# A change to a kernel

A Trainium2 kernel in raw Bass. Each change is traced through the code before it is run; then its result is given, and at the end why.

## The inputs

From the reference program:

~~~python
kernel_name = 'mk_adj_ffn_d1_adj_256_90e4c5'
~~~

The reference program's inputs, by name, type and shape:

~~~text
x: float32 [4096, 256]
adj: float32 [4096, 4096]
L0_gnn_W: float32 [256, 256]
L0_gnn_a: float32 [512]
L0_ffn_Wr: float32 [256, 8]
L0_ffn_br: float32 [8]
L0_ffn_ln_g: float32 [8, 256]
L0_ffn_ln_b: float32 [8, 256]
L0_ffn_W1: float32 [8, 256, 1024]
L0_ffn_b1: float32 [8, 1024]
L0_ffn_W2: float32 [8, 1024, 256]
L0_ffn_b2: float32 [8, 256]
~~~

## The kernel

This version passes the check below. Parts that the changes do not touch are left out, as marked.

~~~python
from contextlib import ExitStack
import concourse.bass as bass
from concourse import mybir
ALU = mybir.AluOpType
ACT = mybir.ActivationFunctionType
F32 = mybir.dt.float32
F16 = mybir.dt.float16
BF16 = mybir.dt.bfloat16
U32 = mybir.dt.uint32
I32 = mybir.dt.int32
P = 128
SLOPE = 0.2
LN_EPS = 1e-5
MASKED = 1.0e15
LOSCALE = 1024.0
DUMP = 256
PSCALE = 1024.0
def build(nc, x, adj, gnn_w, gnn_a, w_r, b_r, ln_g, ln_b, w1, b1, w2, b2, out):
    N, D = x.shape
    E = w_r.shape[1]
    HID = w1.shape[2]
    T = N // P
    KD = D // P
    HC = HID // P
    G = 4
    GJ = T // G
    GW = GJ * P
    HALF = N // 2
    S = 2
    R = S * P
    REGION = N + R
    ROW = D + 4
    RB = 4
    NBATCH = T // RB
    RING = 2 * RB
    XRING = 6
    CHUNKS = 4
    CW = KD * HID // 2
    GS = G - 1
    TS = GS * GJ
    XC = 8
    TC = T // XC
    NB = 2 * N // R
    FT = NB + E - 1
    NSEG = 2 * E
    XR = 4
    assert D == 256 and HID == 1024 and E == 8 and CW == 1024 and T % 4 == 0 and NB % XR == 0
    rows_dram = nc.dram_tensor("rows_dram", [E * REGION, ROW], F32, kind="Internal").ap()
    wsplit_dram = nc.dram_tensor("wsplit_dram", [E * CHUNKS, P, 2 * CW], F16, kind="Internal").ap()
# ... lines 50 to 54 left out
    with ExitStack() as ctx:
        def sb(name, shape, dt, stack=ctx):
            return stack.enter_context(nc.sbuf_tensor(name, shape, dt))
        def sem(name):
            return ctx.enter_context(nc.semaphore(name))
        def row_like(buffer, start, width):
            return buffer[:, start:start + width]
        tp = [ctx.enter_context(nc.psum_tensor(f"tp{u}", [P, GW], F32)) for u in range(2)]
        acc = [ctx.enter_context(nc.psum_tensor(f"acc{u}", [P, 2 * D], F32)) for u in range(2)]
        xt_ps = ctx.enter_context(nc.psum_tensor("xt_ps", [P, 512], F32))
        rt_ps = ctx.enter_context(nc.psum_tensor("rt_ps", [P, 512], F32))
        x1 = [sb(f"x1_{r}", [P, D], F32) for r in range(XRING)]
        ident = sb("ident", [P, P], F32)
        count = sb("count", [P, E], F32)
        iota_e = sb("iota_e", [P, E], F32)
        iota_e1 = sb("iota_e1", [P, E], F32)
        table_e = sb("table_e", [1, FT], I32)
        table_row = sb("table_row", [1, FT], I32)
        tail_row = sb("tail_row", [1, E], I32)
        b2_rep = sb("b2_rep", [P, E * D], F32)
        g_cols = sb("g_cols", [P, E, KD], F32)
        b_cols = sb("b_cols", [P, E, KD], F32)
# ... lines 77 to 82 left out
        sc = [sb(f"sc{u}", [P, N], F32, front) for u in range(2)]
        wh = sb("wh", [P, TS, 2, D], F16, front)
        wh32 = sb("wh32", [P, GJ, D], F32, front)
        pt_hi = [sb(f"pt_hi{g}", [P, GW], F16, front) for g in range(GS)]
# ... lines 87 to 147 left out
        w_sb = sb("w_sb", [P, E * CHUNKS * 2 * CW], F16, ffn_stack)
# ... lines 149 to 233 left out
        s_wr = sem("w_ready_in_order")
        s_b2 = sem("b2_loaded")
        s_xs = [sem(f"xs_loaded{r}") for r in range(XR)]
        s_wt = sem("ffn_gate_done")
# ... lines 238 to 252 left out
        def chain(eng, sem_, base):
            n = [0]
            def link(ins):
                n[0] += 1
                ins.then_inc(sem_, 1)
                eng.wait_ge(sem_, base + n[0])
            return link, n
        X1 = 4
        TOP = 4
        def halves(t):
            return S if not isinstance(t, int) or t < NB else 1
        def total(t, each):
            return each * S * t if not isinstance(t, int) or t <= NB else each * (S * NB + t - NB)
        def after(o, k, more):
            return XR * o + k + more, (k + more) % XR, o + (k + more) // XR
        def tiles(eng, body):
            for t in range(XR):
                body(t // XR, t % XR)
            with eng.Fori(1, NB // XR - 1) as o:
                for k in range(XR):
                    body(o, k)
            for t in range(NB - XR, FT):
                body(t // XR, t % XR)
        def apart(eng):
            eng.sem_inc(s_apart, 1)
        def within(i, first, last):
            return not isinstance(i, int) or first <= i <= last
        TO = T // 2
        def chunks(chunk):
            for c in range(XC + 1):
                chunk(c, c * TC)
        def in_batch(b):
            return 0 <= b < NBATCH
        def x_tile(i):
            return x_early[:, i, :] if i < T // 2 else x_rest[:, i - T // 2, :]
        @block.sync
        def _(sp):
# ... lines 290 to 297 left out
            def load_adj(i, h):
                sp.dma_start(adj_sb[:, h * HALF:(h + 1) * HALF], adj_tiles[i, :, h * HALF:(h + 1) * HALF]).then_inc(s_adj[h], 16)
            def load_w(e, q):
                src = w1_view[e, q] if q < 2 else w2_view[e, q - 2]
                dst = wf[q]
                if q >= 2:
                    dst = dst.rearrange("p (c d) -> p c d", d=D)
                sp.dma_start(dst, src).then_inc(s_wf[q], 16)
            def store_w(j):
                sp.wait_ge(s_wsp, j + 1)
                sp.dma_start(wsplit_dram[j], wsp[j % CHUNKS][:, :]).then_inc(s_wst[j % CHUNKS], 16)
# ... lines 309 to 316 left out
            def store_x1(n):
                sp.wait_ge(s_x1, X1 * n + 3)
                sp.dma_start(out_view[:, n, :], x1[n % XRING][:, :]).then_inc(s_out, 16)
            def load_x1(n):
                if n >= XRING:
                    sp.wait_ge(s_row, n - XRING + 1)
                    sp.wait_ge(s_out, 16 * (n - XRING + 2))
                sp.dma_start(x1[n % XRING][:, :], x_view[:, n, :]).then_inc(s_xr[n % XRING], 16)
            def tile_step(i):
                e, q = i // CHUNKS, i % CHUNKS
                if i >= CHUNKS:
                    store_x1(i - CHUNKS)
                if i + 1 < T:
                    for h in range(2):
                        sp.wait_ge(s_mk[h], i + 1)
                        load_adj(i + 1, h)
                if i >= 3:
                    store_w(i - 3)
                load_w(e, q)
                load_x1(i)
# ... lines 337 to 340 left out
            for i in range(T):
                tile_step(i)
                if i == CHUNKS:
                    sp.dma_start(b2_rep[:, :], b2.rearrange("(o e) d -> o (e d)", o=1).broadcast_to([P, E * D])).then_inc(s_b2, 16)
            for j in range(T - 3, T):
                store_w(j)
            def load_chunk(j):
                sp.dma_start(w_sb[:, j * 2 * CW:(j + 1) * 2 * CW], wsplit_dram[j]).then_inc(s_we[j // CHUNKS], 16)
# ... lines 349 to 378 left out
        def _(pool):
            pool.memset(ident[:, :], 0.0).then_inc(s_ps, 1)
            pool.memset(tri[:, :], 1.0).then_inc(s_ps, 1)
            pool.memset(half_neg[:, :], -0.5).then_inc(s_ps, 1)
# ... lines 383 to 385 left out
            pool.wait_ge(s_ps, 6)
            pool.affine_select(out=ident[:, :], in_=ident[:, :], compare_op=ALU.not_equal, fill=1.0, base=0,
                               pattern=[[-1, P]], channel_multiplier=1).then_inc(s_pc, 1)
            pool.affine_select(out=tri[:, :], in_=tri[:, :], compare_op=ALU.is_gt, fill=0.0, base=0,
# ... lines 390 to 392 left out
            pool.iota(iota_e[:, :], [[1, E]], base=0, channel_multiplier=0,
                      allow_small_or_imprecise_dtypes=True).then_inc(s_pc, 1)
            pool.iota(iota_e1[:, :], [[1, E]], base=1, channel_multiplier=0,
                      allow_small_or_imprecise_dtypes=True).then_inc(s_pc, 1)
            pool.iota(count[:, :], [[REGION, E]], base=0, channel_multiplier=0,
                      allow_small_or_imprecise_dtypes=True).then_inc(s_pc, 1)
            pool.iota(iota_t[:, :], [[1, FT]], base=0, channel_multiplier=0,
                      allow_small_or_imprecise_dtypes=True).then_inc(s_pc, 1)
            pool.iota(dest[:, :], [[P, T]], base=0, channel_multiplier=1,
                      allow_small_or_imprecise_dtypes=True).then_inc(s_pc, 1)
            for c in range(XC):
                cols = slice(c * TC, (c + 1) * TC)
# ... lines 405 to 408 left out
            def cast_w(e, q):
                if e > 0:
                    pool.wait_ge(s_wst[q], 16 * e)
                src = w1_view[e, q] if q < 2 else w2_view[e, q - 2]
                dst = wsp[q][:, 0:CW]
                if q >= 2:
                    dst = dst.rearrange("p (c d) -> p c d", d=D)
                pool.dma_start(dst, src).then_inc(s_wc[q], 16)
            def w_rest(e, q):
                pool.wait_ge(s_wf[q], 16 * e + 16)
                pool.wait_ge(s_wc[q], 16 * e + 16)
                pool.tensor_tensor(wf[q], wf[q], wsp[q][:, 0:CW], ALU.subtract).then_inc(s_wp, 1)
# ... lines 421 to 429 left out
                pool.tensor_tensor(mr[:, :], m[:, :, 0], r[:, 0:RB], ALU.mult).then_inc(s_mr, 1)
                pool.tensor_tensor(gs[:, :], va[:, 0:RB], r[:, 0:RB], ALU.mult).then_inc(s_mr, 1)
                pool.wait_ge(s_mr, 2 * b + 1)
                pool.tensor_scalar(nb[b % 2][:, :], mr[:, :], -1.0, 0.0, ALU.mult, ALU.add).then_inc(s_nb, 1)
                pool.wait_ge(s_mr, 2 * b + 2)
                pool.tensor_tensor(g2[b % 2][:, :], gs[:, :], r[:, RB:2 * RB], ALU.mult).then_inc(s_g2, 1)
            def gates(b):
                at = RB * (b % 2)
                row = rows[:, at:at + RB, :]
                pool.wait_ge(s_ge, b + 1)
                pool.tensor_scalar(both[:, :], exp_gap[:, :], 1.0, 1.0, ALU.mult, ALU.add).then_inc(s_gt, 1)
                pool.tensor_copy(row[:, :, D], dest[:, RB * b:RB * b + RB]).then_inc(s_meta, 1)
                pool.wait_ge(s_gt, 4 * b + 1)
                pool.tensor_tensor(first[:, :], both[:, :], neg_one[:, :], ALU.pow).then_inc(s_gt, 1)
                pool.wait_ge(s_top2, TOP * b + 3)
                pool.tensor_scalar(row[:, :, D + 3], idxf[:, :, 0], 1.0, 1.0, ALU.mult, ALU.add).then_inc(s_meta, 1)
                pool.wait_ge(s_gt, 4 * b + 2)
                pool.tensor_tensor(row[:, :, D + 1], exp_gap[:, :], first[:, :], ALU.mult).then_inc(s_gt, 1)
                pool.wait_ge(s_gt, 4 * b + 3)
                pool.tensor_tensor(row[:, :, D + 2], first[:, :], row[:, :, D + 1], ALU.subtract).then_inc(s_gt, 1)
            def scatter_rows(b, k):
                pool.wait_ge(s_slot, b + 1)
                pool.wait_ge(s_meta, 2 * b + 2)
                pool.wait_ge(s_gt, 4 * b + 4)
                for c in range(2):
                    pool.indirect_dma_start(
                        out=rows_dram[:, :], out_offset=bass.IndirectOffsetOnAxis(ap=slot[b % 2][:, k, c:c + 1], axis=0),
                        in_=rows[:, RB * (b % 2) + k, :], in_offset=None).then_inc(s_sc[RB * (b % 2) + k], 16)
            def attend(i):
                b, q = (i - 1) // RB - 2, (i - 1) % RB
                if in_batch(b):
                    if q == 0:
                        gates(b)
                    scatter_rows(b, q)
                if i + 1 < T:
                    w_rest((i + 1) // CHUNKS, (i + 1) % CHUNKS)
                if i % RB == 0 and in_batch(i // RB - 1):
                    row_scales(i // RB - 1)
                if i + 2 < T:
                    cast_w((i + 2) // CHUNKS, (i + 2) % CHUNKS)
            cast_w(0, 0)
            cast_w(0, 1)
            w_rest(0, 0)
            for i in range(T + RB + 1):
                attend(i)
            gates(NBATCH - 1)
            for k in range(RB):
                scatter_rows(NBATCH - 1, k)
            for r in range(RING):
                pool.wait_ge(s_sc[r], 32 * T // RING)
            for q in range(CHUNKS):
                pool.wait_ge(s_wst[q], 16 * E)
            pool.wait_ge(s_av, G * T)
            pool.wait_ge(s_tab, 1)
            pool.iota(dump[:, :], [[P, S]], base=N, channel_multiplier=1,
                      allow_small_or_imprecise_dtypes=True).then_inc(s_du, 1)
            pool.wait_ge(s_du, 1)
            def index(t, r, o):
                e = pool.value_load(table_e[0:1, bass.ds(t, 1)], min_val=0, max_val=E - 1)
                pool.wait_ge(s_xs[r], 16 * o + 16)
                apart(pool)
                ns = halves(t)
                for s in range(ns):
                    pool.tensor_scalar(dz[:, s:s + 1], xs[r][:, s, D + 3:D + 4], 0.0, dump[:, s:s + 1], ALU.is_equal,
                                       ALU.mult).then_inc(s_dz, 1)
                pool.tensor_copy(expert[:, :], iota_e1[:, bass.ds(e, 1)]).then_inc(s_ex, 1)
                pool.wait_ge(s_dz, total(t + 1, 1))
                apart(pool)
                for s in range(ns):
                    pool.tensor_scalar(yidx[r][:, s:s + 1], xs[r][:, s, D:D + 1], 1.0, dz[:, s:s + 1], ALU.mult,
                                       ALU.add).then_inc(s_yi, 1)
                pool.wait_ge(s_ex, t + 1)
                apart(pool)
                for s in range(ns):
                    pool.tensor_scalar(dw[:, s:s + 1], xs[r][:, s, D + 3:D + 4], expert[:, 0:1],
                                       xs[r][:, s, D + 2:D + 3], ALU.is_equal, ALU.mult).then_inc(s_dw, 1)
                pool.wait_ge(s_dw, total(t + 1, 1))
                apart(pool)
                pool.tensor_tensor(weight[r][:, 0:ns], xs[r][:, 0:ns, D + 1], dw[:, 0:ns], ALU.add).then_inc(s_wt, 1)
            def scatter_y(t, r):
                pool.wait_ge(s_yi, total(t + 1, 1))
                pool.wait_ge(s_y, t + 1)
                if within(t, 1, FT):
                    pool.wait_ge(s_ysc, total(t, 16))
                apart(pool)
                for s in range(halves(t)):
                    pool.indirect_dma_start(
                        out=out[:, :], out_offset=bass.IndirectOffsetOnAxis(ap=yidx[r][:, s:s + 1], axis=0),
                        in_=y_sb[r % 2][:, s, :], in_offset=None, compute_op=ALU.add).then_inc(s_ysc, 16)
            def ffn(o, k):
                if within(XR * o + k, 0, FT - 3):
                    index(*after(o, k, 2))
                scatter_y(XR * o + k, k)
            index(0, 0, 0)
            index(1, 1, 0)
            pool.wait_ge(s_out, 16 * (T + 1))
            tiles(pool, ffn)
        @block.tensor
        def _(pe):
            pe.wait_ge(s_pc, 8)
            def project_t(i, k4):
                u = k4 % 2
                pe.wait_ge(s_xn, i + 1)
                if within(i, 2, T):
                    pe.wait_ge(s_xnt, i - 1)
                for k in range(KD):
                    m = pe.transpose(tp[u][:, k * P:(k + 1) * P], xn4[k4][:, k * P:(k + 1) * P], ident[:, :])
                m.then_inc(s_xnt_ps, 1)
            def project(i, u):
                pe.wait_ge(s_xnt, i + 1)
                if within(i, 2, T):
                    pe.wait_ge(s_whl, i - 1)
                    pe.wait_ge(s_tr, 2 * i - 2)
                for k in range(KD):
                    pe.matmul(tp[u][:, 512:512 + D + 2], xnt[u][:, k * P:(k + 1) * P], wcat[:, k, :],
                              start=(k == 0), stop=(k == KD - 1))
                for k in range(KD):
                    m = pe.matmul(acc[u][:, 0:P], wa_rep[:, k, :], xnt[u][:, k * P:(k + 1) * P],
                                  start=(k == 0), stop=(k == KD - 1))
                m.then_inc(s_wh, 1)
            def first_steps(c, start):
                for k in range(min(TC, T + 2 - start)):
                    first_step(start + k, k)
            def first_step(i, k):
                u = k % 2
                if within(i, 0, T - 1):
                    project_t(i, k)
                if isinstance(i, int) and i == 1:
                    pe.wait_ge(s_wa, 1)
                if within(i, 1, T):
                    project(i - 1, 1 - u)
            chunks(first_steps)
            def p_transpose(i, u, g):
                if g % 2 == 0:
                    pe.wait_ge(s_e[g // 2], i + 1)
                if g == 0 and i > 0:
                    pe.wait_ge(s_lo, GS * i)
                if g == 1 and i > 0:
                    pe.wait_ge(s_hi, G * i)
                if g > 1:
                    pe.wait_ge(s_lo, GS * i + g - 1)
                for c in range(GJ):
                    m = pe.transpose(tp[g % 2][:, c * P:(c + 1) * P], sc[u][:, (GJ * g + c) * P:(GJ * g + c + 1) * P], ident[:, :])
                m.then_inc(s_t, 1)
            def av(i, u, g):
                o = acc[u][:, 0:D]
                if g < GS:
                    pe.wait_ge(s_lo, GS * i + g + 1)
                else:
                    pe.wait_ge(s_hi, G * i + G)
                if g == 0 and within(i, 2, T):
                    pe.wait_ge(s_x1, X1 * (i - 2) + 3)
                for c in range(GJ):
                    j = GJ * g + c
                    cols = slice(c * P, (c + 1) * P)
                    if g < GS:
                        pe.matmul(o, pt_hi[g][:, cols], wh[:, j, 0, :], start=(j == 0), stop=False)
                        pe.matmul(o, pt_hi[g][:, cols], wh[:, j, 1, :], start=False, stop=False)
                        m = pe.matmul(o, pt_lo[g][:, cols], wh[:, j, 0, :], start=False, stop=False)
                    else:
                        m = pe.matmul(o, pt32[:, cols], wh32[:, c, :], start=False, stop=(c == GJ - 1))
                m.then_inc(s_av, 1)
            def router_t(b, h):
                pe.wait_ge(s_row, RB * b + 2 * h + 2)
                if b + h > 0:
                    pe.wait_ge(s_xlt, 2 * b + h)
                for j in range(2):
                    for k in range(KD):
                        m = pe.transpose(xt_ps[:, (j * KD + k) * P:(j * KD + k + 1) * P],
                                         rows[:, RB * (b % 2) + 2 * h + j, k * P:(k + 1) * P], ident[:, :])
                m.then_inc(s_xlp, 1)
            def router_mm(b, h):
                pe.wait_ge(s_xlt, 2 * b + h + 1)
                if b > 0:
                    pe.wait_ge(s_slot, b)
                for j in range(2):
                    o = rt_ps[:, (2 * h + j) * E:(2 * h + j + 1) * E]
                    for k in range(KD):
                        m = pe.matmul(o, xnt_b[:, (j * KD + k) * P:(j * KD + k + 1) * P], w_r_sb[:, k, :], start=(k == 0),
                                      stop=(k == KD - 1))
                m.then_inc(s_lg, 1)
            def router_pos(b):
                pe.wait_ge(s_oh, b + 1)
                for k in range(RB):
                    o = rt_ps[:, 64 + k * E:64 + (k + 1) * E]
                    pe.matmul(o, tri[:, :], oh[:, k, :], start=True, stop=(k == 0))
                    for j in range(k):
                        pe.matmul(o, ones[:, :], oh[:, j, :], start=False, stop=(j == k - 1))
                for k in range(RB):
                    m = pe.matmul(rt_ps[:, 64 + RB * E:64 + RB * E + E], ones[:, :], oh[:, k, :], start=(k == 0), stop=(k == RB - 1))
                m.then_inc(s_pos, 1)
            def attend(i):
                u, b, q = i % 2, i // RB - 1, i % RB
                now = i < T
                if now:
                    p_transpose(i, u, 0)
                    p_transpose(i, u, 1)
                if 1 <= i <= T:
                    av(i - 1, 1 - u, 2)
                    av(i - 1, 1 - u, 3)
                if in_batch(b) and q == 2:
                    router_t(b, 0)
                if now:
                    p_transpose(i, u, 2)
                    av(i, u, 0)
                if in_batch(b) and q == 2:
                    router_mm(b, 0)
                    router_t(b, 1)
                if in_batch(b) and q == 3:
                    router_pos(b)
                if now:
                    p_transpose(i, u, 3)
                    av(i, u, 1)
                if in_batch(b) and q == 2:
                    router_mm(b, 1)
            pe.wait_ge(s_whl, T)
            for i in range(T + RB):
                attend(i)
            def ffn_t(t, r, o):
                pe.wait_ge(s_xs[r], 16 * o + 16)
                if within(t, 1, FT):
                    pe.wait_ge(s_xg, t)
                ns = halves(t)
                for k in range(KD):
                    for s in range(ns):
                        m = pe.transpose(xt_ps[:, (k * ns + s) * P:(k * ns + s + 1) * P], xs[r][:, s, k * P:(k + 1) * P],
                                         ident[:, :])
                m.then_inc(s_xtp, 1)
            def expert_of(t):
                return pe.value_load(table_e[0:1, bass.ds(t, 1)], min_val=0, max_val=E - 1)
            def up(t):
                e = expert_of(t)
                pe.wait_ge(s_wr, e * CHUNKS + CHUNKS)
                pe.wait_ge(s_xh, t + 1)
                rt = halves(t) * P
                for c in range(HC):
                    if c % (HC // 2) == 0 and within(t, 1, FT):
                        pe.wait_ge(s_ge1, 2 * t - 1 + c // (HC // 2))
                    o = tp[c // 4][:, (c % 4) * rt:(c % 4 + 1) * rt]
                    for k in range(KD):
                        at = e * (CHUNKS * 2 * CW) + k * 2 * CW + c * P
                        w_hi = w_sb[:, bass.ds(at, P)]
                        w_lo = w_sb[:, bass.ds(at + CW, P)]
                        cols = slice(k * rt, (k + 1) * rt)
                        pe.matmul(o, w_hi, x_hi[:, cols], start=(k == 0), stop=False)
                        pe.matmul(o, w_hi, x_lo[:, cols], start=False, stop=False)
                        m = pe.matmul(o, w_lo, x_down[:, cols], start=False, stop=(k == KD - 1))
                    if c % (HC // 2) == HC // 2 - 1:
                        m.then_inc(s_g1, 1)
            def down(t, u):
                e = expert_of(t)
                pe.wait_ge(s_hh, t + 1)
                if within(t, 1, FT):
                    pe.wait_ge(s_yc, total(t, 2))
                ns = halves(t)
                for c in range(HC):
                    w_both = w_blocks[:, bass.ds(e * CHUNKS + 2 + c // 4, 1), :, (c % 4) * D:(c % 4 + 1) * D].rearrange("p a z n -> p (a z) n")
                    w_hi = w_both[:, 0, :]
                    for s in range(ns):
                        pe.matmul(acc[s][:, :], h_hi[u][:, (c * ns + s) * P:(c * ns + s + 1) * P], w_both,
                                  start=(c == 0), stop=False, skip_group_check=True)
                    for s in range(ns):
                        m = pe.matmul(acc[s][:, 0:D], h_lo[u][:, (c * ns + s) * P:(c * ns + s + 1) * P], w_hi,
                                      start=False, stop=(c == HC - 1), skip_group_check=True)
                m.then_inc(s_down, 1)
            pe.wait_ge(s_tab, 1)
            for r in range(RING):
                pe.wait_ge(s_sc[r], 32 * T // RING)
            ffn_t(0, 0, 0)
            ffn_t(1, 1, 0)
            up(0)
            def ffn(o, k):
                t = XR * o + k
                if within(t, 0, FT - 2):
                    up(t + 1)
                if within(t, 0, FT - 3):
                    ffn_t(*after(o, k, 2))
                down(t, k % 2)
            tiles(pe, ffn)
        @block.scalar
        def _(act):
            def mask(n, u, h):
                act.wait_ge(s_adj[h], 16 * (n + 1))
                if within(n, 2, T):
                    act.wait_ge(s_b, n - 1)
                cols = slice(h * HALF, (h + 1) * HALF)
                act.activation(bias_sb[u][:, cols], adj_sb[:, cols], ACT.Relu, bias=big[:, 0:1], scale=-3.0e38).then_inc(s_mk[h], 1)
            def first_steps(c, start):
                if XC - 2 <= c < XC:
                    mask(0, 0, c - XC + 2)
                for k in range(min(TC, T + 2 - start)):
                    first_step(start + k, k % 2)
            def first_step(i, u):
                if within(i, 0, T - 1):
                    act.wait_ge(s_xnt_ps, i + 1)
                    if within(i, 2, T):
                        act.wait_ge(s_wh, i - 1)
                    act.activation(xnt[u], tp[u][:, 0:D], ACT.Copy).then_inc(s_xnt, 1)
                if within(i, 1, T):
                    n, v = i - 1, 1 - u
                    act.wait_ge(s_wh, n + 1)
                    dst = wh32[:, n - TS, :] if n >= TS else wh[:, n, 0, :]
                    act.activation(dst, tp[v][:, 512:512 + D], ACT.Copy).then_inc(s_whh, 1)
                    act.activation(t_row[:, n * P:(n + 1) * P], acc[v][:, 0:P], ACT.Copy, scale=-1.0).then_inc(s_tr, 1)
                    act.activation(t2_row[:, n * P:(n + 1) * P], acc[v][:, 0:P], ACT.Copy, scale=-SLOPE).then_inc(s_tr, 1)
            act.wait_ge(s_ds, 1)
            act.activation(early[:, :], big[:, :], ACT.Copy)
            chunks(first_steps)
            def exps(n, u, h):
                if h == 0:
                    act.wait_ge(s_b, n + 1)
                cols = slice(h * HALF, (h + 1) * HALF)
                act.activation(sc[u][:, cols], sc[u][:, cols], ACT.Exp, bias=mn[u][:, 0:1], scale=-1.0,
                               accum_out=rsum[u][:, h:h + 1]).then_inc(s_e[h], 1)
            def p_hi(i, g):
                act.wait_ge(s_t, G * i + g + 1)
                if within(i, 1, T):
                    act.wait_ge(s_av, G * i + g - 3)
                dst = pt_hi[g] if g < GS else pt32
                act.activation(dst[:, :], tp[g % 2][:, :], ACT.Copy, scale=PSCALE).then_inc(s_hi, 1)
            def normalise(b, k):
                act.wait_ge(s_nb, b + 1)
                if b > 1:
                    act.wait_ge(s_sc[RB * (b % 2) + k], 32 * (b // 2))
                at = RB * (b % 2) + k
                act.activation(rows[:, at, 0:D], x1[(RB * b + k) % XRING][:, :], ACT.Identity, bias=nb[b % 2][:, k:k + 1],
                               scale=rs[b % 2][:, k:k + 1]).then_inc(s_row, 1)
            def gate_exp(b):
                act.wait_ge(s_top, b + 1)
                if b > 0:
                    act.wait_ge(s_gt, 4 * b)
                act.activation(exp_gap[:, :], gap_l[:, :], ACT.Exp).then_inc(s_ge, 1)
            def w_scaled(n):
                q = n % CHUNKS
                act.wait_ge(s_wp, n + 1)
                act.activation(wsp[q][:, CW:2 * CW], wf[q], ACT.Copy, scale=LOSCALE).then_inc(s_wsp, 1)
            def router(b, h):
                act.wait_ge(s_xlp, 2 * b + h + 1)
                if b + h > 0:
                    act.wait_ge(s_lg, 2 * b + h)
                act.activation(xnt_b[:, :], xt_ps[:, :], ACT.Copy).then_inc(s_xlt, 1)
            def attend(i):
                u, b, q = i % 2, i // RB - 1, i % RB
                now = i < T
                ahead = i + 2 < T
                if now:
                    p_hi(i, 0)
                    p_hi(i, 1)
                if ahead:
                    mask(i + 2, u, 0)
                if i + 1 < T:
                    exps(i + 1, 1 - u, 0)
                    exps(i + 1, 1 - u, 1)
                if in_batch(b) and q == 1:
                    for k in range(RB):
                        normalise(b, k)
                if in_batch(b) and q == 2:
                    router(b, 0)
                if now:
                    p_hi(i, 2)
                    w_scaled(i)
                if ahead:
                    mask(i + 2, u, 1)
                if in_batch(b) and q == 2:
                    router(b, 1)
                if now:
                    p_hi(i, 3)
                if in_batch(b) and q == 3:
                    gate_exp(b)
            mask(1, 1, 0)
            mask(1, 1, 1)
            exps(0, 0, 0)
            exps(0, 0, 1)
            for i in range(T + RB):
                attend(i)
            act.wait_ge(s_tail_in, 1)
            for k in range(1, E, 2):
                row = act.value_load(tail_row[0:1, k:k + 1], min_val=0, max_val=E * REGION - R)
                act.dma_start(rows_dram[bass.ds(row, R), :].rearrange("(s p) d -> p s d", p=P),
                              zrow[:, :].rearrange("p (s d) -> p s d", s=S)).then_inc(s_tail, 16)
            def load_x(t, r, o):
                if within(t, XR, FT):
                    act.wait_ge(s_xtp, t - XR + 1)
                    act.wait_ge(s_wt, t - XR + 1)
                row = act.value_load(table_row[0:1, bass.ds(t, 1)], min_val=0, max_val=E * REGION - R)
                ns = halves(t)
                act.dma_start(xs[r][:, 0:ns, :],
                              rows_dram[bass.ds(row, ns * P), :].rearrange("(s p) d -> p s d", p=P)).then_inc(s_xs[r], 16)
            def expert_of(t):
                return act.value_load(table_e[0:1, bass.ds(t, 1)], min_val=0, max_val=E - 1)
            def scaled(t):
                e = expert_of(t)
                act.wait_ge(s_xtp, t + 1)
                if within(t, 1, FT):
                    act.wait_ge(s_xh, t)
                rt = halves(t) * P
                for k in range(KD):
                    ins = act.activation(xg[:, k * rt:(k + 1) * rt], xt_ps[:, k * rt:(k + 1) * rt], ACT.Identity,
                                         bias=b_cols[:, bass.ds(e, 1), k], scale=g_cols[:, bass.ds(e, 1), k])
                ins.then_inc(s_xg, 1)
            def gelu(t, half):
                e = expert_of(t)
                act.wait_ge(s_g1, 2 * t + 1 + half)
                if half == 0 and within(t, 1, FT):
                    act.wait_ge(s_hh, t)
                rt = halves(t) * P
                for c in range(half * HC // 2, (half + 1) * HC // 2):
                    ins = act.activation(hf[:, c * rt:(c + 1) * rt], tp[half][:, (c % 4) * rt:(c % 4 + 1) * rt], ACT.Gelu,
                                         bias=b1_cols[:, bass.ds(e, 1), c])
                ins.then_inc(s_ge1, 1)
            act.wait_ge(s_tab, 1)
            for r in range(RING):
                act.wait_ge(s_sc[r], 32 * T // RING)
            for q in range(CHUNKS):
                act.wait_ge(s_wst[q], 16 * E)
            act.wait_ge(s_tail, 16 * E)
            act.wait_ge(s_av, G * T)
            for t in range(XR):
                load_x(t, t, 0)
            scaled(0)
            scaled(1)
            gelu(0, 0)
            gelu(0, 1)
            def ffn(o, k):
                t = XR * o + k
                if within(t, 0, FT - 2):
                    gelu(t + 1, 0)
                if within(t, 0, FT - 3):
                    scaled(t + 2)
                if within(t, 0, FT - 2):
                    gelu(t + 1, 1)
                if within(t, 0, FT - XR - 1):
                    load_x(*after(o, k, XR))
            tiles(act, ffn)
        @block.vector
        def _(dve):
            link, n = chain(dve, s_ds, 0)
            link(dve.memset(big[:, :], MASKED))
            def project_a():
                dve.wait_ge(s_par, 16 * 2)
                dve.wait_ge(s_pc, 8)
                for k in range(KD):
                    for h in range(2):
                        ins = dve.tensor_tensor_reduce(wjunk[k][:, h * D:(h + 1) * D], wcat[:, k, 0:D], a_rep[:, h, :], 1.0, 0.0,
                                                       ALU.mult, ALU.add, wcat[:, k, D + h:D + h + 1])
                link(ins)
                for k in range(KD):
                    ins = dve.tensor_scalar(wa_rep[:, k, :], ones[:, :], wcat[:, k, D + 1:D + 2], None, ALU.mult)
                ins.then_inc(s_wa, 1)
            def stats(i):
                dve.bn_stats(bst[:, i, :], x_tile(i)).then_inc(s_st, 1)
            def moments(c):
                m, v, g = (buffer[:, c * TC:(c + 1) * TC] for buffer in (mean, var, gap))
                b = bst[:, c * TC:(c + 1) * TC, :]
                dve.wait_ge(s_st, TC * c + TC)
                dve.tensor_tensor(m, b[:, :, 1], b[:, :, 4], ALU.add)
                dve.tensor_tensor(g, b[:, :, 1], b[:, :, 4], ALU.subtract)
                dve.tensor_tensor(v, b[:, :, 2], b[:, :, 5], ALU.add).then_inc(s_mom, 1)
                dve.wait_ge(s_mom, 3 * c + 1)
                dve.scalar_tensor_tensor(out=g, in0=g, scalar=D / 4.0, in1=g, op0=ALU.mult, op1=ALU.mult).then_inc(s_mom, 1)
                dve.wait_ge(s_mom, 3 * c + 2)
                dve.tensor_tensor(v, v, g, ALU.add).then_inc(s_mom, 1)
                dve.wait_ge(s_mom, 3 * c + 3)
                dve.tensor_scalar(v, v, 1.0 / D, None, ALU.mult).then_inc(s_var, 1)
                dve.tensor_scalar(m, m, 0.5, None, ALU.mult).then_inc(s_mean, 1)
            def normalise(i, k):
                if within(i, TC, T):
                    dve.wait_ge(s_xnt_ps, i - TC + 1)
                dve.tensor_scalar(xn4[k][:, :], x_tile(i), mean[:, i:i + 1], rstd[:, i:i + 1],
                                  ALU.subtract, ALU.mult).then_inc(s_xn, 1)
# ... lines 900 to 913 left out
            def first_step(i, k):
                if within(i, 0, T - 3):
                    normalise(i + 2, (k + 2) % TC)
                if within(i, 2, T + 1):
                    n, u = i - 2, k % 2
                    dve.wait_ge(s_whh, n + 1)
                    ins = dve.tensor_copy(s_col[:, n:n + 1], tp[u][:, 512 + D:512 + D + 1])
                    if n < TS:
                        ins = dve.tensor_tensor(wh[:, n, 1, :], tp[u][:, 512:512 + D], wh[:, n, 0, :], ALU.subtract)
                    ins.then_inc(s_whl, 1)
            for c in range(2):
# ... lines 925 to 943 left out
            def scores(n, u, h):
                if within(n, 2, T):
                    dve.wait_ge(s_t, G * (n - 2) + 2 * h + 2)
                cols = slice(h * HALF, (h + 1) * HALF)
                dve.scalar_tensor_tensor(out=sc[u][:, cols], in0=t_row[:, cols], scalar=s_col8[:, bass.ds(n, 1)],
                                         in1=t2_row[:, cols], op0=ALU.add, op1=ALU.min).then_inc(s_c, 1)
            def masked(n, u):
                dve.wait_ge(s_c, 2 * n + 2)
                dve.wait_ge(s_dg, n + 1)
                apart(dve)
                dve.tensor_tensor_reduce(sc[u][:, :], sc[u][:, :], bias_sb[u][:, :], 1.0, 3.0e38,
                                         ALU.add, ALU.min, mn[u][:, 0:1]).then_inc(s_b, 1)
            def diagonal(n, u):
                for h in range(2):
                    dve.wait_ge(s_mk[h], n + 1)
                diag = bias_sb[u][:, n * P:(n + 1) * P]
                dve.tensor_tensor(diag, diag, off_diag[:, :], ALU.mult).then_inc(s_dg, 1)
            def p_lo(i, g):
                dve.wait_ge(s_hi, G * i + g + 1)
                dve.scalar_tensor_tensor(out=pt_lo[g][:, :], in0=tp[g % 2][:, :], scalar=PSCALE, in1=pt_hi[g][:, :],
                                         op0=ALU.mult, op1=ALU.subtract).then_inc(s_lo, 1)
            def row_sum(n, u):
                dve.wait_ge(s_e[1], n + 1)
                dve.tensor_scalar(rinv[:, 0:1], rsum[u][:, 0:1], rsum[u][:, 1:2], PSCALE, ALU.add, ALU.mult).then_inc(s_x1, 1)
            def row_reciprocal(n):
                dve.wait_ge(s_x1, X1 * n + 1)
                dve.reciprocal(rinv[:, 1:2], rinv[:, 0:1]).then_inc(s_x1, 1)
            def add_attention(n, u):
                x = x1[n % XRING]
                dve.wait_ge(s_av, G * n + G)
                dve.wait_ge(s_x1, X1 * n + 2)
                dve.wait_ge(s_xr[n % XRING], 16 * (n // XRING + 1))
                dve.scalar_tensor_tensor(out=x[:, :], in0=acc[u][:, 0:D], scalar=rinv[:, 1:2], in1=x[:, :],
                                         op0=ALU.mult, op1=ALU.add).then_inc(s_x1, 1)
            def stats1(n):
                dve.wait_ge(s_x1, X1 * n + 3)
                dve.bn_stats(bs1[:, :], x1[n % XRING][:, :]).then_inc(s_x1, 1)
            def moments1(n):
                b = n // RB
                dve.wait_ge(s_x1, X1 * n + 4)
                if b > 1:
                    dve.wait_ge(s_nb, b - 1)
                dve.bn_aggr(mv[b % 2][:, n % RB, :], bs1[:, :]).then_inc(s_mv1, 1)
            def each(col, width):
                return col.rearrange("p (k a) -> p k a", a=1).broadcast_to([P, RB, width])
            def every(row):
                return row.rearrange("p (a e) -> p a e", a=1).broadcast_to([P, RB, E])
            def logits(b):
                dve.wait_ge(s_lg, 2 * b + 2)
                dve.wait_ge(s_g2, b + 1)
                dve.tensor_tensor(lg[:, :, :], rt_ps[:, 0:RB * E].rearrange("p (k e) -> p k e", e=E), each(g2[b % 2][:, :], E),
                                  ALU.mult).then_inc(s_lgm, 1)
                dve.wait_ge(s_lgm, 2 * b + 1)
                dve.tensor_tensor(lg[:, :, :], lg[:, :, :], every(b_r_rep[:, :]), ALU.add).then_inc(s_lgm, 1)
            def largest(b):
                dve.wait_ge(s_lgm, 2 * b + 2)
                for k in range(RB):
                    ins = dve.max(top8[:, k, :], lg[:, k, :])
                ins.then_inc(s_top2, 1)
            def experts(b):
                dve.wait_ge(s_top2, TOP * b + 1)
                for k in range(RB):
                    ins = dve.max_index(idx8[:, k, :], top8[:, k, :], lg[:, k, :])
                ins.then_inc(s_top2, 1)
            def keep_top(b):
                if b > 0:
                    dve.wait_ge(s_ge, b)
                    dve.wait_ge(s_meta, 2 * b)
                dve.tensor_tensor(gap_l[:, :], top8[:, :, 1], top8[:, :, 0], ALU.subtract).then_inc(s_top, 1)
                dve.wait_ge(s_top2, TOP * b + 2)
                dve.tensor_copy(idxf[:, :, :], idx8[:, :, 0:2]).then_inc(s_top2, 1)
            def one_hots(b):
                dve.wait_ge(s_top2, TOP * b + 3)
                dve.tensor_tensor(oh1[:, :, :], every(iota_e[:, :]), idxf[:, :, 0:1].broadcast_to([P, RB, E]), ALU.is_equal)
                dve.tensor_tensor(oh2[:, :, :], every(iota_e[:, :]), idxf[:, :, 1:2].broadcast_to([P, RB, E]),
                                  ALU.is_equal).then_inc(s_top2, 1)
                dve.wait_ge(s_top2, TOP * b + 4)
                dve.tensor_tensor(oh[:, :, :], oh1[:, :, :], oh2[:, :, :], ALU.add).then_inc(s_oh, 1)
            def choose_rows(b):
                dve.wait_ge(s_pos, b + 1)
                dve.tensor_tensor(posb[:, :, :], rt_ps[:, 64:64 + RB * E].rearrange("p (k e) -> p k e", e=E), every(count[:, :]),
                                  ALU.add).then_inc(s_next, 1)
                dve.wait_ge(s_next, 3 * b + 1)
                dve.tensor_tensor(count[:, :], rt_ps[:, 64 + RB * E:64 + RB * E + E], count[:, :], ALU.add)
                dve.tensor_tensor(junk[0][:, :, :], oh1[:, :, :], posb[:, :, :], ALU.mult)
                dve.tensor_tensor(junk[1][:, :, :], oh2[:, :, :], posb[:, :, :], ALU.mult).then_inc(s_next, 1)
# ... lines 1030 to 1038 left out
            def attend(i):
                u = i % 2
                v = 1 - u
                now, ahead, behind = i < T, i + 1 < T, 1 <= i <= T
                b, q = i // RB - 1, i % RB
                here = in_batch(b)
                if ahead:
                    diagonal(i + 1, v)
                if behind:
                    row_sum(i - 1, v)
                if ahead:
                    masked(i + 1, v)
                if behind:
                    row_reciprocal(i - 1)
                if now:
                    p_lo(i, 0)
                if here and q == 3:
                    logits(b)
                if now:
                    p_lo(i, 1)
                if here and q == 3:
                    largest(b)
                if i + 2 < T:
                    scores(i + 2, u, 0)
                if here and q == 3:
                    experts(b)
                if behind:
                    add_attention(i - 1, v)
                if here and q == 3:
                    keep_top(b)
                    one_hots(b)
                if behind:
                    stats1(i - 1)
                if q == 0 and in_batch(b - 1):
                    choose_rows(b - 1)
                if behind:
                    moments1(i - 1)
                if now:
                    p_lo(i, 2)
                if i + 2 < T:
                    scores(i + 2, u, 1)
# ... lines 1080 to 1088 left out
            dve.wait_ge(s_slot, NBATCH)
            dve.tensor_copy(tail_row[0:1, :], count[0:1, :]).then_inc(s_tail_in, 1)
            dve.wait_ge(s_t, G * T)
            link, n = chain(dve, s_ds, base)
            cnt, half, pair_n, odd, all_odd, end2, twice = (small[0:1, k * E:(k + 1) * E] for k in range(7))
            size, cum, one, jump_n = (small[0:1, (8 + 2 * k) * E:(10 + 2 * k) * E] for k in range(4))
            as_int = twice.bitcast(I32)
            link(dve.scalar_tensor_tensor(out=cnt, in0=iota_e[0:1, :], scalar=-float(REGION), in1=count[0:1, :], op0=ALU.mult, op1=ALU.add))
            link(dve.tensor_scalar(as_int, cnt, P / 2 - 0.5, 1.0 / P, ALU.add, ALU.mult))
            link(dve.tensor_copy(half, as_int))
# ... lines 1099 to 1133 left out
            link(dve.scalar_tensor_tensor(out=row, in0=place, scalar=float(P), in1=row, op0=ALU.mult, op1=ALU.add))
            link(dve.tensor_scalar(past, row, -1.0, count[0:1, E - 1:E], ALU.mult, ALU.add))
            link(dve.tensor_tensor(past, past, ended[:, NSEG - 1, :], ALU.mult))
            link(dve.tensor_tensor(row, row, past, ALU.add))
# ... lines 1138 to 1143 left out
            def split_x(t):
                dve.wait_ge(s_xg, t + 1)
                if within(t, 1, FT):
                    dve.wait_ge(s_g1, 2 * t)
                cols = slice(0, halves(t) * KD * P)
                dve.tensor_copy(x_hi[:, cols], xg[:, cols]).then_inc(s_xc, 1)
                dve.tensor_scalar(x_down[:, cols], xg[:, cols], 1.0 / LOSCALE, None, ALU.mult).then_inc(s_xc, 1)
                dve.wait_ge(s_xc, 2 * t + 2)
                dve.tensor_tensor(x_lo[:, cols], xg[:, cols], x_hi[:, cols], ALU.subtract).then_inc(s_xh, 1)
            def split_h(t, u):
                dve.wait_ge(s_ge1, 2 * t + 2)
                if within(t, 2, FT):
                    dve.wait_ge(s_down, t - 1)
                cols = slice(0, halves(t) * HC * P)
                dve.tensor_copy(h_hi[u][:, cols], hf[:, cols]).then_inc(s_hc, 1)
                dve.wait_ge(s_hc, t + 1)
                dve.tensor_tensor(h_lo[u][:, cols], hf[:, cols], h_hi[u][:, cols], ALU.subtract).then_inc(s_hh, 1)
            def result(t, r):
# ... lines 1162 to 1167 left out
                for s in range(ns):
                    dve.scalar_tensor_tensor(out=y[:, s, :], in0=acc[s][:, D:2 * D], scalar=1.0 / LOSCALE,
                                             in1=b2_rep[:, bass.ds(e * D, D)], op0=ALU.mult, op1=ALU.add).then_inc(s_yc, 1)
                dve.wait_ge(s_yc, total(t, 2) + ns)
                for s in range(ns):
# ... lines 1173 to 1177 left out
                ins.then_inc(s_y, 1)
            dve.wait_ge(s_b2, 16)
            split_x(0)
            split_x(1)
            split_h(0, 0)
            def ffn(o, k):
                t = XR * o + k
                if within(t, 0, FT - 3):
                    split_x(t + 2)
                if within(t, 0, FT - 2):
                    split_h(t + 1, (k + 1) % 2)
                result(t, k)
            tiles(dve, ffn)
_INS = ["x", "adj", "L0_gnn_W", "L0_gnn_a", "L0_ffn_Wr", "L0_ffn_br", "L0_ffn_ln_g", "L0_ffn_ln_b",
        "L0_ffn_W1", "L0_ffn_b1", "L0_ffn_W2", "L0_ffn_b2"]
def kernel(**inputs):
# ... lines 1194 to 1199 left out
    for name in _INS:
        a = _np.ascontiguousarray(inputs[name])
        arrays[f"in_{name}"] = a
        args.append(nc.dram_tensor(f"in_{name}", a.shape, _mybir.dt.from_np(a.dtype), kind="ExternalInput").ap())
    n, d = inputs["x"].shape
    args.append(nc.dram_tensor("out_0", (n + DUMP, d), _mybir.dt.float32, kind="ExternalOutput").ap())
# ... lines 1206 to 1209 left out
~~~

## The check

Each version is built for the chip and then run in the instruction-level simulator with its race detector on. The run must end, and the outputs must be finite and agree with the reference within bounds. A version can fail by a data race, a semaphore race, a deadlock, NaN or inf, wrong values, a read of memory that it has not written, or a refusal by the build. The simulator fills memory that was never written with NaN and refuses most reads of bytes that still belong to an earlier tile.

## Change 1, to the kernel above

~~~diff
--- before.py
+++ after.py
@@ -627,6 +627,11 @@
                 if 1 <= i <= T:
                     av(i - 1, 1 - u, 2)
                     av(i - 1, 1 - u, 3)
+                if i == 0:
+                    busy_early(30)
+                if i == T:
+                    pe.wait_ge(s_b2, 16)
+                    busy_late(6)
                 if in_batch(b) and q == 2:
                     router_t(b, 0)
                 if now:
@@ -642,7 +647,15 @@
                     av(i, u, 1)
                 if in_batch(b) and q == 2:
                     router_mm(b, 1)
+            def busy_early(count):
+                for _ in range(count):
+                    pe.matmul(rt_ps[:, 0:2 * D], wh[:, 0, 0, 0:P], wh[:, 1, :, :].rearrange("p z n -> p (z n)"),
+                              start=True, stop=True)
+            def busy_late(count):
+                for _ in range(count):
+                    pe.matmul(tp[0][:, 0:2 * D], ident[:, :], b2_rep[:, 0:2 * D], start=True, stop=True)
             pe.wait_ge(s_whl, T)
+            busy_early(54)
             for i in range(T + RB):
                 attend(i)
             def ffn_t(t, r, o):
@@ -692,6 +705,7 @@
                         m = pe.matmul(acc[s][:, 0:D], h_lo[u][:, (c * ns + s) * P:(c * ns + s + 1) * P], w_hi,
                                       start=False, stop=(c == HC - 1), skip_group_check=True)
                 m.then_inc(s_down, 1)
+            busy_late(20)
             pe.wait_ge(s_tab, 1)
             for r in range(RING):
                 pe.wait_ge(s_sc[r], 32 * T // RING)
~~~

### Trace

1. The hunks in order.
   - Hunk 1, tensor `attend`: at `i == 0`, 30 matmuls through `busy_early`. At `i == T`, `pe.wait_ge(s_b2, 16)` and 6 matmuls through `busy_late`.
   - Hunk 2: defines `busy_early` (reads `wh[:, 0, 0, 0:P]` and `wh[:, 1, :, :]`, writes `rt_ps[:, 0:512]`) and `busy_late` (reads `ident` and `b2_rep[:, 0:512]`, writes `tp[0][:, 0:512]`). It calls `busy_early(54)` after `pe.wait_ge(s_whl, T)`.
   - Hunk 3: `busy_late(20)` before `pe.wait_ge(s_tab, 1)`. No new matmul increments a semaphore.

2. Sizes. `up` writes `tp[c // 4][:, (c % 4) * rt:...]` with rt = 256, so `tp` needs 1024 columns. Taking GW = 1024 gives GJ = 8, T = 32, N = 4096, TS = 24, TC = 4. That agrees with `E * CHUNKS` = 32 weight pieces for T tile steps. PSUM: each `tp` takes 2 banks, each `acc` 1, `xt_ps` 1, `rt_ps` 1, in all 8. Each new output is 512 fp32 = 2048 bytes, one bank exactly, and starts at a bank boundary.

3. Names. `busy_early` and `busy_late` are defined after `attend` but before `for i in range(T + RB)` calls it, so the closures resolve. The parameter `count` hides the SBUF tensor `count` only inside the two helpers, which do not use that tensor. The hunk 3 call is at the block's own level, after both definitions.

4. Operand legality. `wh` is `[P, TS, 2, D]` fp16. The stationary slice is [128, 128]; the moving one is `"p z n -> p (z n)"` over 2 × 256 contiguous elements, so [128, 512]. `busy_late` uses fp32 on both sides, [128, 128] against [128, 512], with `b2_rep` 2048 columns wide. The Trainium skill's TensorE page puts the moving limit at 128×512 for all dtypes and the output at one bank. Both outputs are fp32 PSUM, so both forms fit.

5. Are `wh` tiles 0 and 1 written when `busy_early(54)` reads them? ACT writes `wh[:, n, 0, :]` and increments `s_whh`. DVE does `dve.wait_ge(s_whh, n + 1)`, then writes `wh[:, n, 1, :]` and increments `s_whl`. PE waits for `s_whl` >= 32, the total over n = 0..31, so all increments have happened, and n = 0 and 1 (both < TS) are complete on both halves. The chain ACT → DVE → PE orders the ACT bytes too.

6. Can `wh` be overwritten later while these reads run? `wh` lives in `front`, and `w_sb` is in `ffn_stack`, which may reuse the space. The waits before `load_chunk` are left out. However, `av` reads `wh` until i = 31 and every busy read is issued at or before i = 0; matmuls start and complete in program order on PE. Any fence sufficient for `av`'s last use of those bytes, `wh[:, 0]` and `wh[:, 1]` being read at g = 0 of every tile, lies after the busy reads.

7. Is anyone using `rt_ps` during the 54 + 30 matmuls? Its PE writers are `router_mm` and `router_pos`. With `b = i // RB - 1`, the first batch b = 0 has i = 4..7: `router_mm(0, 0)` at i = 6, `router_pos(0)` at i = 7. DVE `logits(0)` waits `s_lg` >= 2 and `choose_rows(0)` waits `s_pos` >= 1, both raised by PE instructions after the busy ones. `first_step` on PE uses only `tp` and `acc`. No printed reader exists at i = 0, so no bank collision arises there.

8. Do leftover accumulation bits spoil the router? Each busy matmul is `start=True, stop=True`, leaving bits set on all 512 columns. `router_mm` begins each j with `start=(k == 0)`, which clears the bank and overwrites; k = 1 then adds. `router_pos` starts every k group with `start=True` and finishes it before the next. Busy values therefore reach no sum.

9. `busy_late(6)` at i = 32: might ACT or DVE still be reading `tp[0]`? Its last PE writers are the g = 0 and g = 2 transposes of tile 31. The reads are `p_hi(31, 2)` and `p_lo(31, 2)`. At i = 32 the code first runs `av(31, 1, 2)`, whose wait is `s_lo` >= 3·31 + 3 = 96. That is the 96th and last `p_lo` increment. `p_lo(31, 2)` itself waited `s_hi` >= 4·31 + 3 = 127, which is `p_hi(31, 2)`'s increment. Both reads have finished before the busy write; g = 0 reads are earlier still. `p_hi(31, 3)` reads `tp[1]`, in other banks. `attend(32)` has `now` false, so no transpose follows on `tp[0]`.

10. An early placement would have been dangerous: had the calls stood above the two `av` lines, `tp[0]` would be unprotected. They stand below, and `i == T` satisfies `1 <= i <= T`, so the `av` waits do execute.

11. `b2_rep` and the new wait. SP issues one DMA into `b2_rep` after `tile_step(4)` with `then_inc(s_b2, 16)`. PE waits for the full 16, so all of it has landed; nothing printed rewrites it, and it belongs to `ctx`, not to the reused stacks. A second reader of the semaphore (DVE also waits 16) changes no count. Deadlock? `tile_step(4)` needs `store_x1(0)`, `s_x1` >= 3, which needs `av(0, ., 3)`, issued by PE at i = 1, plus mask and weight progress of early tiles. Nothing there needs PE beyond i = 32. `ident` was covered by `pe.wait_ge(s_pc, 8)`.

12. `busy_late(20)` after the loop: iterations 33..35 print no `tp` use. ACT and DVE next touch `tp[0]` through `gelu(0, 0)`, after `s_g1` >= 1, which `up(0)` raises later on PE. `up(0)` starts each column group with `start=(k == 0)` and finishes all k before the next c, so the bank's cleared bits do no harm. Lines of DVE's table work are left out; PE prints no PSUM product for them to read.

13. Values: `wh` and `b2_rep` are real data, and the dummy products are overwritten before any read. In `rt_ps`, `logits` reads columns 0:32 and `choose_rows` columns 64:104, all written afresh by `router_mm` and `router_pos`.

14. Weighing: the riskiest new access is `busy_late`'s write to `tp[0]` at i = T against the two readers of tile 31's g = 2 block. It is closed by `pe.wait_ge(s_lo, GS * i + g + 1)` in `av(31, 1, 2)`, with `p_lo`'s own `s_hi` wait behind it. No fault remains in the printed lines, so a pass is expected.

Verdict before the run: it passes the check (chance of passing: 94 in 100).

### Result

The version passed the check. It also gave the right result on a Trainium2 chip.

## Why change 1 passed

A near version failed with a data race:

~~~text
RaceCondition: Single-core race (core 0)
WRITE(w_sb) without proper synchronization with prior op READ(wh) which is PE instruction #4204, but this WRITE is only synchronized with PE instructions through #4124. The current op is SDMA packets on HWDGE queue of SP (qSPDynamicHW) engines 0,1,2,3,4,5,6,7,8,9,10,11,12,13,14,15 (#237 on engine 0).
Prior Instruction I-6809 :  PE Matmult out=[dt.float32@tp0_set:[[1024, 128], [1, 512]]] in=[dt.float16@wh_set+512:[[12288, 128], [1, 512]], dt.float16@wh_set:[[12288, 128], [1, 128]]] start_tensor_calc=True stop_tensor_calc=True tile_size=(128, 128) tile_position=(0, 0) 
[cut]
~~~

From that version to this one:

~~~diff
--- before.py
+++ after.py
@@ -629,7 +629,8 @@
                     av(i - 1, 1 - u, 3)
                 if i == 0:
-                    keep_busy(30, rt_ps)
+                    busy_early(30)
                 if i == T:
-                    keep_busy(24, tp[0])
+                    pe.wait_ge(s_b2, 16)
+                    busy_late(6)
                 if in_batch(b) and q == 2:
                     router_t(b, 0)
@@ -647,10 +648,13 @@
                 if in_batch(b) and q == 2:
                     router_mm(b, 1)
-            def keep_busy(count, bank):
+            def busy_early(count):
                 for _ in range(count):
-                    pe.matmul(bank[:, 0:2 * D], wh[:, 0, 0, 0:P], wh[:, 1, :, :].rearrange("p z n -> p (z n)"),
+                    pe.matmul(rt_ps[:, 0:2 * D], wh[:, 0, 0, 0:P], wh[:, 1, :, :].rearrange("p z n -> p (z n)"),
                               start=True, stop=True)
+            def busy_late(count):
+                for _ in range(count):
+                    pe.matmul(tp[0][:, 0:2 * D], ident[:, :], b2_rep[:, 0:2 * D], start=True, stop=True)
             pe.wait_ge(s_whl, T)
-            keep_busy(54, rt_ps)
+            busy_early(54)
             for i in range(T + RB):
                 attend(i)
@@ -702,5 +706,5 @@
                                       start=False, stop=(c == HC - 1), skip_group_check=True)
                 m.then_inc(s_down, 1)
-            keep_busy(80, tp[0])
+            busy_late(20)
             pe.wait_ge(s_tab, 1)
             for r in range(RING):
~~~

The easiest break lay in which bytes the late matmuls read. `wh` is allocated on `front` and `w_sb` on `ffn_stack`; the near version's message shows their bytes overlap, with an SP DMA writing `w_sb` over a PE read of `wh`.

That PE read writes `tp0`, columns 512 wide, so it comes from `keep_busy(24, tp[0])` or `keep_busy(80, tp[0])`. The write is ordered only through PE #4124, and #4204 is 80 later, so the 80 placed after the attention loop are likely: none of them increments a semaphore, and the next PE increment printed after them is `ffn_t`'s `s_xtp`. SP's waits before `load_chunk` are left out.

Here `busy_late` reads `ident[:, :]` and `b2_rep[:, 0:2 * D]`, both on `ctx`, so that overlap is gone. `b2_rep` brings its own need, met by `pe.wait_ge(s_b2, 16)`: the Trainium skill's DMA page says only the full 16 means all data landed. `wh` is still read by `busy_early`, but only up to i = 0, before `av` reads the same bytes again.

On `tp[0]`, `av(31, 1, 2)` first waits `s_lo` >= 96, closing the last readers. The deciding rule, that a reuse of bytes must be ordered after their last read, comes from the message.

The trace in hindsight. The forecast was right. Step 11 decided it against the near version's fault: `b2_rep` "belongs to `ctx`, not to the reused stacks", with step 6 confining the busy reads of `wh` to i = 0 or earlier. Step 9's 96 and 127 recount correctly (3·31 + 3, 4·31 + 3). Step 2's inferred TS = 24 and GW = 1024 are borne out by the message's strides: 24·2·256 = 12288 for `wh`, 1024 for `tp0`.

Step 6 rests on the left-out fence before `load_chunk`, through a comparison with `av`'s later reads. Step 12 notes DVE's left-out table lines. The pass settles both doubts for this run, and the chip result was right as well.

To carry over. When filler matmuls are added after a kernel's last real use of a buffer, check whether a later allocation reuses that buffer's bytes and whether the reusing DMA waits for the filler's completion, for example through an increment on a later PE matmul; if it does not, one cure is to read operands that are never reused.
